# A change to a kernel

A Trainium2 kernel in Tile. Each change is traced through the code before it is run; then its result is given, and at the end why.

## The reference

~~~python
import numpy as np
import jax
import jax.numpy as jnp
def _softmax(x, axis=-1):
    return jax.nn.softmax(x, axis=axis)
def _gelu(x):
    return jax.nn.gelu(x, approximate=True)
def _silu(x):
    return jax.nn.silu(x)
def _sigmoid(x):
    return jax.nn.sigmoid(x)
def _layernorm(x, axis=-1, eps=1e-5):
    m = jnp.mean(x, axis=axis, keepdims=True)
    v = jnp.var(x, axis=axis, keepdims=True)
    return (x - m) / jnp.sqrt(v + eps)
def _scatter_add(tgt, idx, src, axis=0):
    return tgt.at[idx].add(src)
def _segment_sum(src, seg, n):
    return jax.ops.segment_sum(src, seg, n)
kernel_name = 'mk_adj_resnorm_d2_adj_512_050c91'
def setup_inputs(seed: int = 0):
    np.random.seed(seed)
    _w = jnp.asarray
    def _rec_inputs():
        import jax
        import jax.numpy as jnp
        _gk = jax.random.key(seed)
        x = -0.0002928 + 1 * jax.random.normal(jax.random.fold_in(_gk, 1), (3327, 512), jnp.float32)
        _a = jax.random.bernoulli(jax.random.fold_in(_gk, 2), 0.00961827, (3327, 3327))
        _af = _a.astype(jnp.float32)
        adj = _af
        return x, adj
    x, adj = _rec_inputs()
    def _L0_gnn_setup():
        import jax, jax.numpy as jnp
        import numpy as np
        N = 8192
        D = 512
        L = 2
        NEG_SLOPE = 0.01
        def _gat_layer(x, W, adj):
            proj = x @ W
            Wh, Ws = jnp.split(proj, 2, axis=-1)
            scores = Wh @ Ws.T
            a = jax.nn.softmax(scores, axis=-1) * adj
            out = a @ Wh
            out = out + x
            return jax.nn.leaky_relu(out, NEG_SLOPE)
        key = jax.random.key(seed)
        k1, k2, k3 = jax.random.split(key, 3)
        inputs = jax.random.normal(k1, (N, D), dtype=jnp.float32)
        adj = jax.random.randint(k2, (N, N), 0, 2).astype(jnp.float32)
        W_stack = jax.random.normal(k3, (L, D, 2 * D), dtype=jnp.float32) * (1.0 / np.sqrt(D))
        return {'inputs': inputs, 'adj': adj, 'W_stack': W_stack}
    _L0_gnn_all = _L0_gnn_setup()
    _L0_gnn_in = {k: v for k, v in _L0_gnn_all.items() if k in ('W_stack', )}
    del _L0_gnn_all
    def _L1_gnn_setup():
        import jax, jax.numpy as jnp
        import numpy as np
        def _bin_sign(v):
            return jnp.sign(v)
        def _bin_sign_z(v):
            return jnp.maximum(jnp.sign(v), 0.0)
        key = jax.random.key(seed)
        k1, k2, k3 = jax.random.split(key, 3)
        N, D_IN, D_OUT = (8192, 512, 512)
        x = jax.random.normal(k1, (N, D_IN), dtype=jnp.float32)
        support = jax.random.uniform(k2, (N, N), dtype=jnp.float32)
        weight = jax.random.normal(k3, (D_OUT, D_IN), dtype=jnp.float32)
        return {'x': x, 'support': support, 'weight': weight}
    _L1_gnn_all = _L1_gnn_setup()
    _L1_gnn_in = {k: v for k, v in _L1_gnn_all.items() if k in ('weight', )}
    del _L1_gnn_all
    return {
        "x": x,
        "adj": adj,
        "L0_gnn_W_stack": _L0_gnn_in["W_stack"],
        "L1_gnn_weight": _L1_gnn_in["weight"],
    }
def reference(x, adj, L0_gnn_W_stack, L1_gnn_weight):
    import jax
    import jax.numpy as jnp
    def _L0_gnn_ref(inputs, adj, W_stack):
        import jax, jax.numpy as jnp
        import numpy as np
        N = 8192
        D = 512
        L = 2
        NEG_SLOPE = 0.01
        def _gat_layer(x, W, adj):
            proj = x @ W
            Wh, Ws = jnp.split(proj, 2, axis=-1)
            scores = Wh @ Ws.T
            a = jax.nn.softmax(scores, axis=-1) * adj
            out = a @ Wh
            out = out + x
            return jax.nn.leaky_relu(out, NEG_SLOPE)
        x = inputs
        for l in range(W_stack.shape[0]):
            x = _gat_layer(x, W_stack[l], adj)
        return x
    def _L1_gnn_ref(x, support, weight):
        import jax, jax.numpy as jnp
        import numpy as np
        def _bin_sign(v):
            return jnp.sign(v)
        def _bin_sign_z(v):
            return jnp.maximum(jnp.sign(v), 0.0)
        bw = _bin_sign(weight)
        ba = _bin_sign_z(x)
        xw = ba @ bw.T
        out = support @ xw
        return jax.nn.relu(out)
    x = _layernorm(x + _L0_gnn_ref(x, adj, L0_gnn_W_stack), axis=-1)
    x = _layernorm(x + _L1_gnn_ref(x, adj, L1_gnn_weight), axis=-1)
    return x
_drawn_inputs = setup_inputs
def setup_inputs(seed=0):
    import zlib
    import numpy as np
    out = dict(_drawn_inputs(seed))
    spreads = {}
    factors = {}
    for name, (base, spread) in spreads.items():
        noise = np.random.default_rng([zlib.crc32(name.encode()), seed]).standard_normal(out[name].shape)
        drawn = base * np.exp(spread * noise) if base else spread * noise
        out[name] = jnp.asarray(drawn.astype(out[name].dtype))
    for name, factor in factors.items():
        out[name] = (out[name] * factor).astype(out[name].dtype)
    return out
~~~

## The kernel

This version passes the check below. Parts that the changes do not touch are left out, as marked.

~~~python
from contextlib import ExitStack
import concourse.bass as bass
import concourse.tile as tile
from concourse import mybir
from concourse.bass import ts
from concourse.masks import make_identity
from concourse._compat import with_exitstack
F32 = mybir.dt.float32
F16 = mybir.dt.float16
F8 = mybir.dt.float8e4
BF16 = mybir.dt.bfloat16
I32 = mybir.dt.int32
# ... lines 13 to 16 left out
P = 128
# ... lines 18 to 20 left out
HW = CW // 2
# ... lines 22 to 47 left out
):
    nc = tc.nc
    N, D = x.shape
    L = w_stack.shape[0]
# ... lines 52 to 69 left out
    keep = ctx.enter_context(tc.tile_pool(name="keep", bufs=1))
    ring = ctx.enter_context(tc.tile_pool(name="ring", bufs=2))
    ops = ctx.enter_context(tc.tile_pool(name="ops", bufs=2))
    small = ctx.enter_context(tc.tile_pool(name="small", bufs=4))
    ps_ch = ctx.enter_context(tc.tile_pool(name="ps_ch", bufs=3, space=PSUM))
    ps_acc = ctx.enter_context(tc.tile_pool(name="ps_acc", bufs=4, space=PSUM))
    ps_tr = ctx.enter_context(tc.tile_pool(name="ps_tr", bufs=1, space=PSUM))
    LOOK = 2 * NQ + 5
    SBUFS = LOOK + 4
    def slot(shape, dtype, name):
        return ring.tile(shape, dtype, tag="s", bufs=SBUFS, name=name)
# ... lines 81 to 101 left out
    deg = keep.tile([P, NQ, HW], F8, name="deg")
    nc.vector.memset(deg.rearrange("p g i -> p (g i)").bitcast(F32), 0.0)
    dull = keep.tile([P, 2 * HW], F8, name="dull")
# ... lines 105 to 112 left out
    adj_d = tc.dram_tile([NQ, P, NQ, 2, HW], F8, name="adj_d")
# ... lines 114 to 182 left out
    def left_sums(a11, a12, a21, a22, s1, s2, s3, s4, eng=nc.vector):
        return sums_by(
            eng, (s1, a21, a22, ALU.add), (s2, s1, a11, ALU.subtract),
            (s3, a11, a21, ALU.subtract), (s4, a12, s2, ALU.subtract),
# ... lines 187 to 194 left out
        for w, _ in todo:
# ... lines 196 to 205 left out
        at = [
            ((i + 0.5) / len(part), n, do) if callable(do) else (do[0], n, do[1])
            for n, part in enumerate(lists) for i, do in enumerate(part)
        ]
        for _, _, do in sorted(at, key=lambda e: e[:2]):
# ... lines 211 to 235 left out
        at = {n: held[n // 4][:, n % 4] for n in range(6)}
# ... lines 237 to 317 left out
    def sums_w(l):
        wsum_of[l] = ops.tile([P, 4, 2, HD], F32, tag="gb", bufs=1, name=f"wsum_{l}")
# ... lines 320 to 340 left out
    def project(l, pre):
# ... lines 342 to 356 left out
        def transpose_first(lane, pair):
            pool, tag = lane
            if pair == 0:
                xTs[0] = pre.tile([P, KD, CW], F32, tag="xT", bufs=2, name=f"xT_{l}_0")
# ... lines 361 to 369 left out
        def transpose_x_begin(c):
            xTs[c] = pre.tile([P, KD, CW], F32, tag="xT", bufs=2, name=f"xT_{l}_{c}")
# ... lines 372 to 379 left out
        wa = pre.tile([P, KD, D], F32, tag="wa", bufs=1, name=f"wa_{l}")
# ... lines 381 to 395 left out
        m = pre.tile([P, KD, D], F32, tag="m", bufs=1, name=f"m_{l}")
        if l == 0:
            m_of[l] = [m[:, 0:2], m[:, 2:4]]
        msum = pre.tile([P, 4, 2, HD], F32, tag="msum", bufs=1, name=f"msum_{l}")
# ... lines 400 to 565 left out
    def attention(l, att):
# ... lines 567 to 574 left out
        ga = ops.tile([P, 7, 2, HW], F32, tag="ga", bufs=1, name=f"ga_{l}")
        gb = ops.tile([P, 5, 2, HW], F32, tag="gb", bufs=1, name=f"gb_{l}")
# ... lines 577 to 629 left out
        def quad_scores(c, i):
            mine = halves_of(c)
            w = len(mine) * P
            for q in (2 * i, 2 * i + 1):
                for g in mine:
                    sc[g, q] = slot([P, 2, HW], F32, f"s_{l}_{g}_{q}")
            lo, hi = mine[0], mine[-1]
# ... lines 637 to 642 left out
            def fresh(n):
                at[n] = att.tile([P, w], F32, tag=n, bufs=1, name=f"q{n}_{l}_{c}_{i}")
# ... lines 645 to 673 left out
            for r, b, name in (
                (11, "P", "c10"), (8, "Q", "c21"), (23, "P", "c11"), (14, "Q", "c31"),
                (22, "Q", "u2"), (1, "P", "c30"), (25, "Q", "u3"), (20, "R", "c01"),
                (4, "P", "c20"), (13, "R", "c00"),
            ):
                got.append((place[r] + 0.03, lambda b=b, name=name: keep_as(b, name)))
            for r, b, name, other in (
                (16, "R", "c10", "c10"), (12, "P", "c31", "c31"), (9, "R", "c11", "c11"),
                (21, "Q", "c10", "c10"), (7, "P", "c00", "c00"), (24, "S", "u3", "u3"),
                (6, "P", "c01", "c01"), (5, "Q", "c01", "c01"), (15, "S", "c20", "c20"),
                (18, "P", "c21", "c21"), (2, "Q", "c11", "c11"), (10, "T", "c21", "c21"),
                (17, "V", "c30", "c30"), (0, "T", "c31", "c31"),
            ):
                got.append((
                    place[r] + 0.082, lambda name=name, b=b, other=other: out(name, b, other)
                ))
            got += [
                (place[21] + 0.09, lambda: seed("Q", "u2")),
                (place[6] + 0.09, lambda: more("c30")),
                (4.2, lambda: more("c00")),
            ]
            tops = [(g, q) for q in (2 * i, 2 * i + 1) for g in mine]
            for n, (g, q) in enumerate(tops):
                place_ = ((4.79, 5.49, 5.79, 6.49) if i < NQ // 2 - 1 else (4.35, 4.79, 5.35, 5.79))[n]
                got.append((place_, lambda g=g, q=q: maximum(g, q)))
            for at_, do in got:
                k = int(at_ // 1)
                early.setdefault(v + k, []).append((at_ - k, do))
        def maximum(i, q):
            t = sc[i, q]
            if q == NQ - 1 and pad:
                nc.vector.tensor_scalar(
                    t[:, 1], t[:, 1], there[:, 0:1], there[:, 1:2], ALU.mult, ALU.add
                )
            if q == 1:
                top[i] = att.tile([P, 2, HW], F32, tag=f"top{i % 2}", bufs=1,
                                  name=f"top_{l}_{i}")
                nc.vector.tensor_tensor(top[i], sc[i, 0], t, ALU.max)
            elif q > 1:
                nc.vector.tensor_tensor(top[i], top[i], t, ALU.max)
        def scores(c, q, s):
            if dense(c) and q // 2 in quads:
                if (q % 2, s) == (0, 0):
                    quad_scores(c, q // 2)
                return []
            mine = halves_of(c)
            if s == 0:
                for i in mine:
                    sc[i, q] = slot([P, 2, HW], F32, f"s_{l}_{i}_{q}")
            w = len(mine) * P
            lo, hi = sc[mine[0], q][:, :, :w], sc[mine[-1], q][:, :, HW - w :]
            c11, c21, c12, c22 = lo[:, 0], lo[:, 1], hi[:, 0], hi[:, 1]
            def copied(name, bank):
                ch[name] = att.tile([P, w], F32, tag=name, bufs=1, name=f"{name}_{l}_{c}_{q}")
                nc.scalar.copy(ch[name], ch[bank])
            def z1():
                product(c, q, "Z", A11, B11, True)
                ch["X"] = ps_ch.tile([P, w], F32, tag="ch", name=f"pX_{l}_{c}_{q}")
                nc.scalar.copy(ch["X"], ch["Z"])
            def y5():
                product(c, q, "Y", S1, T1, True)
                copied("p5", "Y")
            def z6():
                product(c, q, "Z", S2, T2, False)
                copied("u2", "Z")
            def y3():
                product(c, q, "Y", S4, B22, False)
            def add12():
                nc.vector.tensor_tensor(c12, ch["Y"], ch["u2"], ALU.add)
            def z7():
                product(c, q, "Z", S3, T3, False)
            def add22():
                nc.vector.tensor_tensor(c22, ch["Z"], ch["p5"], ALU.add)
            def x2():
                product(c, q, "X", A12, B21, False)
                nc.scalar.copy(c11, ch["X"])
            def z4():
                product(c, q, "Z", A22, T4, False)
                nc.scalar.copy(c21, ch["Z"])
            if s == 1:
# ... lines 754 to 760 stand in the diff
                    for i, plan in zip(mine, plans):
                        for (n, at), do in zip(plan, column_max(i)):
                            early.setdefault(v + n, []).append((at, do))
            if s == 0:
                return [(0.06, z1), (0.31, y5), (0.56, z6), (0.81, y3), (0.94, add12)]
            return [
                (0.02, z7), (0.15, add22), (0.35, x2), (0.68, z4),
            ] + [(0.62, lambda i=i: maximum(i, q)) for i in mine[1:]]
        def column_max(g):
            w = HW // B
            part = small.tile([P, w], F32, tag="mxq", bufs=1, name=f"mxq_{l}_{g}")
            quad = small.tile([P, P // B, w], F32, tag="mx4", bufs=1, name=f"mx4_{l}_{g}")
            whole = small.tile([P, w], F32, tag="mx", bufs=1, name=f"mx_{l}_{g}")
            t = top[g]
            folded, turned = t[:, 0], t[:, 1]
            copy = nc.vector.tensor_copy if g < 1 else nc.scalar.copy
            def offsets():
                off[g] = att.tile([P, HW], F32, tag="off", bufs=1, name=f"off_{l}_{g}")
                return off[g]
            def fold():
                nonlocal folded
                if g % 2:
                    folded = att.tile([P, HW], F32, tag="fold", bufs=1, name=f"fold_{l}_{g}")
                nc.vector.tensor_tensor(folded, t[:, 0], t[:, 1], ALU.max)
            def turn():
                nonlocal turned
                if g % 2:
                    turned = offsets()
                nc.vector.transpose(turned, folded)
                nc.vector.reduce_max(
                    part, turned.rearrange("p (r u) -> p r u", u=B), axis=AX.X
                )
            def across():
                for a in range(P // B):
                    copy(quad[:B, a], part[ts(a, B)])
                nc.vector.reduce_max(
                    whole[:B], quad[:B].rearrange("p a r -> p r a"), axis=AX.X
                )
            def along():
                for a in range(1, P // B):
                    copy(whole[ts(a, B)], whole[:B])
            def back():
                to = off[g] if g % 2 else offsets()
                nc.vector.transpose(
                    to.rearrange("p (r u) -> p r u", u=B),
                    whole.unsqueeze(2).to_broadcast([P, w, B]),
                )
                if half_cols(g)[1] < HW:
                    nc.vector.memset(to[:, half_cols(g)[1] :], -FAR)
            return fold, turn, across, along, back
        def load_adj(g, q):
            i0, n = half_cols(g)
            at = att.tile([P, 2, HW], F32, tag="adj", bufs=4, name=f"adj_{l}_{g}_{q}")
            adj[g, q] = at
            def some(j, m, w=HW):
                k = j * N + i0
                if k + m * N <= N * N:
                    return adjT.rearrange("j i -> (j i)")[k : k + m * N].rearrange(
                        "(j i) -> j i", i=N
                    )[:, :w]
                return adjT[j : j + m, i0 : i0 + w]
            j1, j2 = 2 * q * P, (2 * q + 1) * P
            r = rows(2 * q + 1)
            if r == P:
                nc.sync.dma_start(
                    out=at, in_=some(j1, 2 * P).rearrange("(a p) i -> p a i", p=P)
                )
                return
            nc.sync.dma_start(out=at[:, 0], in_=some(j1, P))
            cut = r - r % 16
            nc.sync.dma_start(out=at[:cut, 1], in_=some(j2, cut))
            nc.sync.dma_start(out=at[cut : r - 1, 1], in_=some(j2 + cut, r - 1 - cut))
            nc.sync.dma_start(out=at[r - 1 : r, 1, :n], in_=some(j2 + r - 1, 1, n))
            if n < HW:
                nc.sync.dma_start(out=at[r - 1 : r, 1, n:], in_=some(j2 + r - 2, 1)[:, n:])
            nc.sync.dma_start(out=at[r:, 1], in_=some(j2, P - r))
        def spread(g):
            nc.scalar.copy(beside[l][:, 0], off[g])
        def shift(g, q):
            s = sc[g, q]
            at = beside[l][:, 0:1]
            nc.vector.tensor_tensor(s, s, at.to_broadcast([P, 2, HW]), ALU.subtract)
        def exponential(g, q):
            if q == 0:
                total[g] = att.tile([P, 2, HW], F32, tag="total", name=f"total_{l}_{g}")
                nc.scalar.activation(total[g], sc[g, q], AF.Exp)
            nc.scalar.activation(sc[g, q], sc[g, q], AF.Exp)
        def running(g, q):
            if q > 0:
                nc.vector.tensor_tensor(total[g], total[g], sc[g, q], ALU.add)
        def masked(g, q):
            s = sc[g, q]
            nc.vector.tensor_tensor(s, s, adj[g, q], ALU.mult)
# ... lines 854 to 860 stand in the diff
            for a in range(2):
                nc.gpsimd.tensor_tensor(deg[:, g], deg[:, g], adj[g, q][:, a], ALU.add, saturate=False)
        def keep_blocks(g, q):
            nc.gpsimd.dma_start(out=adj_d[g][:, q], in_=adj.pop((g, q, "b")))
        def exact(g, q):
            at = adj.pop((g, q))
            i = g * NQ + q
            at = at.rearrange("p a i -> p (a i)")
            nc.vector.scalar_tensor_tensor(
                dull, at, 0.0, at, ALU.is_gt, ALU.not_equal, accum_out=cnt[:, i : i + 1],
                saturate=False,
            )
        def sums(g, q, s):
            t = att.tile([P, 3, P], F32, tag="as", bufs=3, name=f"as_{l}_{g}_{q}")
            a11, a21, a12, a22 = s[:, 0, :P], s[:, 0, P:], s[:, 1, :P], s[:, 1, P:]
            s2, s3, s4 = (t[:, i] for i in range(3))
            nc.gpsimd.tensor_tensor(s3, a11, a21, ALU.subtract)
            nc.gpsimd.tensor_tensor(a21, a21, a22, ALU.add)
            nc.gpsimd.tensor_tensor(s2, a21, a11, ALU.subtract)
            nc.gpsimd.tensor_tensor(s4, a12, s2, ALU.subtract)
            asum[g, q] = a11, a12, s2, s3, a21, s4, a22
        def load_ws(g, q):
            t = att.tile([P, 4, HD], F32, tag="ws", bufs=WS, name=f"ws_{l}_{g}_{q}")
            nc.sync.dma_start(out=t, in_=ws_d[l][q])
            ws[g, q] = t
        def values(g, q):
            sc.pop((g, q))
            a = asum.pop((g, q))
            t = ws.pop((g, q))
            w = wh[q]
            b = w[:, 0], w[:, 1], t[:, 1], t[:, 2], t[:, 0], w[:, 2], t[:, 3]
            if q == 0:
                acc[g] = [
                    ps_acc.tile([P, 2, HD], F32, tag="acc", name=f"acc_{l}_{g}_{i}")
                    for i in range(4)
                ]
            def one(i):
                nc.tensor.matmul(
                    acc[g][i // 2][:, i % 2], a[i], b[i],
                    start=(q == 0 and i % 2 == 0), stop=(q == NQ - 1), skip_group_check=True,
                )
            got = [((i + 0.5) / 7, lambda i=i: one(i)) for i in range(7)]
            if q == NQ - 1:
                got += [
                    (at, lambda i=i: take_out(g, i))
                    for i, at in ((1, 0.34), (3, 0.59), (5, 0.91), (6, 1.06))
                ]
            return got
        def take_out(g, i):
            def s(name):
                out_[name] = att.tile([P, HD], F32, tag=f"o{name}", bufs=1,
                                      name=f"o{name}_{l}_{g}")
                return out_[name]
            if i == 1:
                out_[g] = [
                    ring.tile([P, D], F32, tag="h", name=f"h_{l}_{t}") for t in half_tiles(g)
                ]
            lo, hi = (out_.get(g) or (None, None))
            if i == 1:
                nc.scalar.copy(s("p1"), acc[g][0][:, 0])
                nc.vector.tensor_tensor(lo[:, :HD], acc[g][0][:, 1], out_["p1"], ALU.add)
            elif i == 3:
                nc.vector.tensor_tensor(s("u2"), acc[g][1][:, 0], out_["p1"], ALU.add)
                nc.vector.tensor_tensor(s("u3"), acc[g][1][:, 1], out_["u2"], ALU.add)
            elif i == 5:
                c12 = lo[:, HD:]
                nc.vector.tensor_tensor(c12, acc[g][2][:, 0], out_["u2"], ALU.add)
                nc.vector.tensor_tensor(hi[:, HD:], acc[g][2][:, 0], out_["u3"], ALU.add)
                nc.vector.tensor_tensor(c12, acc[g][2][:, 1], c12, ALU.add)
            elif i == 6:
                nc.vector.tensor_tensor(hi[:, :HD], acc[g][3][:, 0], out_["u3"], ALU.add)
        def finish(g):
            sm = total[g][:, 0]
            nc.gpsimd.tensor_tensor(sm, sm, total[g][:, 1], ALU.add)
            pz = beside[l][:, 1].rearrange("p (i r) -> p i r", i=2)
            rz = small.tile([P, 2], F32, tag="rz", name=f"rz_{l}_{g}")
            hs = out_.pop(g)
            mine = half_tiles(g)
            held = {}
            def norm():
# ... lines 941 to 944 left out
            def fetch(i):
                t = mine[i]
# ... lines 947 to 951 left out
            def scaled(i):
                r = rows(mine[i])
# ... lines 954 to 957 left out
            def leaky(i):
                hh = hs[i]
                r = rows(mine[i])
# ... lines 961 to 963 left out
            def stored(i):
                t, hh = mine[i], hs[i]
# ... lines 966 to 975 left out
            def statistics(i):
                t, hh = mine[i], hs[i]
# ... lines 978 to 981 left out
            def signs(i):
                t, hh = mine[i], hs[i]
                r = rows(t)
                top_ = att.tile([P, HD], F16, tag="op1", bufs=1, name=f"ba_{t}")
# ... lines 986 to 988 left out
                if g < SOON:
                    to = att.tile([P, HD], F16, tag="ou2", bufs=1, name=f"pk_{t}")
# ... lines 991 to 1041 left out
                early.setdefault(n1 - 4 + n, []).append((0.95, lambda n=n: load_h(n)))
        else:
            end = len(ahead) - LOOK
            parts = []
            for i in range(2 * KD):
                h, t = divmod(i, KD)
                early[end - 22 + 2 * i] = [(0.9, lambda h=h, t=t: load_w_laid(l + 1, h, t))]
                early.setdefault(end - 6 + i, []).append(
                    (0.75, lambda h=h, t=t: turn_w(l + 1, h, t))
                )
            def begin_m():
                m_of[l + 1] = [
                    ops.tile([P, 2, D], F32, tag="xs", name=f"m{e}_{l + 1}") for e in range(2)
                ]
            early[end + 3] = [(0.9, lambda: load_w(l + 1, 0))]
            n = len(steps) - end - 3
            early[end + 2] = [(0.2, begin_m)]
            for i, do in enumerate(product_m(l + 1, ch_lane)):
                early.setdefault(end + 3 + i * n // (KD * KD), []).append(
                    (0.3 + 0.4 * (i % 2), do)
                )
            early.setdefault(end + 7, []).append((0.6, lambda: parts.extend(sums_w(l + 1))))
            def turn_first(a):
                if a == 0:
                    x_first[l + 1] = ops.tile(
                        [P, KD, CW], F32, tag="ga", bufs=1, name=f"xT_{l + 1}_0"
                    )
                turn_x(x_first[l + 1], a, laid.pop(0))
            def load_first(a):
                laid.append(slot([P, P // B, P], F32, f"xr_{l + 1}_{a}"))
                load_laid(nc.sync, laid[-1], x1_d[ts(a, P), :], P)
            def keys_of_first(a):
                of, todo = key_sums(l + 1, a, a, x_first[l + 1])
                run(todo)
                keys_first[l + 1, a] = of, []
            laid, n = [], len(steps)
            for a in range(CT):
                early.setdefault(n - 9 + a, []).append((0.9, lambda a=a: load_first(a)))
                early.setdefault(n - 4 + a // 2, []).append((0.45, lambda a=a: turn_first(a)))
            for a in range(CT // 2):
                early.setdefault(n - 2, []).append((0.6 + a / 10, lambda a=a: keys_of_first(a)))
            for i in range(4):
                early.setdefault(end + 7 + i, []).append((0.65, lambda: parts.pop(0)()))
        first = NQ * (NQ - 3) - 4
        mine = [i for i, e in enumerate(steps) if e[1] % L == l]
        late = [i for i in mine if i >= first][::-1]
        alone = list(range(11 - LOOK, -2, 2))
        room = [i for i, e in enumerate(steps[:first]) if e[1] % L != l and 3 <= e[1] < 10]
        places = alone + [
            room[n * len(room) // (len(late) - len(alone))] for n in range(len(late) - len(alone))
        ]
        blocks = {i: steps[i] for i in mine if i < first}
        blocks.update({i: steps[j] for i, j in zip(places, late)})
        later, after = [], []
        for v in range(-LOOK - 4, len(steps)):
            u = v + LOOK
            if 0 <= v + WS - 1 < len(steps):
                load_ws(*steps[v + WS - 1])
            if 0 <= v + 4 < len(steps):
                load_adj(*steps[v + 4])
            if v + 4 in blocks and (v + 4 < 0 or blocks[v + 4] != steps[v + 4]):
                load_adj(*blocks[v + 4])
            if 0 <= u + 2 < len(ahead):
                c, q, h = ahead[u + 2]
                if h == 0:
                    load_xs(c, q)
            if u == -4:
                load_gs(0, 0, 7)
            c, i = divmod(u, 2 * NQ)
            if 0 <= c < NC - 1 and 22 <= i < 25:
                load_gs(c + 1, 2 * i - 44, 1 if i == 24 else 2)
            if dense(c) and i == 0 and quads:
                for n, at, do in query_sums(c):
                    early.setdefault(v + n, []).append((at, do))
            work, after = after, []
            if 0 <= c < NC - 1 and i == 2 * NQ - 1:
                work += [
                    (at, lambda c=c, n=n: load_gs(c + 1, n)) for n, at in ((5, 0.43), (6, 0.8))
                ]
            if 0 <= v + 3 < len(steps):
# ... lines 1122 to 1134 stand in the diff
                    (0.6, lambda: narrow(*of)), (0.61, lambda: degrees(*of)),
                    (0.66, lambda: exact(*of)),
                ]
                after.append((0.5, lambda of=of: keep_blocks(*of)))
            if later and (last or v + 2 not in blocks or len(later) > 5 - v % NQ // 2):
                work += [(0.8, later.pop(0))]
            if 0 <= u < len(ahead):
                work += scores(*ahead[u])
            if v >= 0:
                work += values(*steps[v])
            work += early.get(v, [])
            for _, do in sorted(work, key=lambda e: e[0]):
                do()
            if v >= 0 and steps[v][1] == NQ - 1:
                later += finish(steps[v][0])
            if last:
                load_products(v)
        if not last:
            for do in later:
                do()
            return
        some = part(1, 0, EARLY) + part(2, 0, EARLY)
        for n, do in enumerate(later):
            do()
            for e in some[20 * n : 20 * n + 20]:
                aggregate(*e)
        finale(att)
    JL = 4
    NS = -(-NQ // JL)
    SOON = NQ - 3
    EARLY = NQ - 1
    pk, ah, po, whole = {}, {}, {}, {}
    def packed(t):
        return pk[t // 4][:, t % 4]
    def load_products(v):
        n = v - NQ * SOON - NQ
        if n == -1:
            for j in (5, 6):
                pk[j] = slot([P, 4, HD], F16, f"pk_{j}")
            if rows(NT - 1) < P:
                nc.gpsimd.memset(packed(NT - 1), 0.0)
        if 0 <= n < SOON:
            if n % 2 == 0:
                pk[n // 2] = pk.get(n // 2) or slot([P, 4, HD], F16, f"pk_{n // 2}")
            a = n % 2 * 2
            nc.sync.dma_start(
                out=pk[n // 2][:, a : a + 2], in_=pk_d[:, 2 * n : 2 * n + 2]
            )
        n = v - NQ * (NQ - 2) - 5
        if 0 <= n < NS:
            load_aggregate(0, n)
        n = v - NQ * NQ + 3 * NS
        if 0 <= n < 3 * NS:
            load_aggregate(1 + n // NS, n % NS)
    def part(g, lo, hi):
        if g == NQ - 1:
            return [(g, p, a, e) for e in range(2) for p in range(lo, hi) for a in range(2)]
        return [(g, p, a, e) for p in range(lo, hi) for a in range(2) for e in range(2)]
    def load_aggregate(g, s):
        n = min(JL, NQ - s * JL)
        t = slot([P, JL, 2, HW], F8, f"ahl_{g}_{s}")
        nc.sync.dma_start(out=t[:, :n], in_=adj_d[g][:, s * JL : s * JL + n])
        for p in range(n):
            ah[g, s * JL + p] = t[:, p]
    def aggregate(g, p, a, e):
        if (p, a, e) == (0, 0, 0):
            pool, tag = tr_lane if g % 4 == 3 else ch_lane
            if g == NQ - 1:
                po[g] = [pool.tile([P, HW], F32, tag=tag, name=f"agg_{g}_{k}") for k in range(2)]
            else:
                whole[g] = pool.tile([P, 2, HW], F32, tag=tag, name=f"agg_{g}")
                po[g] = [whole[g][:, 0], whole[g][:, 1]]
        begin = (p, a) == (0, 0) and (e == 0 or g == NQ - 1)
        nc.tensor.matmul(
            po[g][e], packed(2 * p + a)[:, ts(e, P)], ah[g, p][:, a],
            start=begin, stop=(p, a) == (NQ - 1, 1), skip_group_check=True,
        )
    r_of, h_of, pw, out_of, late = {}, {}, {}, {}, {}
    def constants(lo, hi):
        if lo == 0:
            late["nmr"] = small.tile([P, NT], F32, tag="nmr", bufs=1, name="nmr")
            late["near"] = small.tile([P, 1], F32, tag="near", bufs=1, name="near")
# ... lines 1217 to 1232 left out
    def checks_of():
        def exact_all():
            late["bad"] = small.tile([P, 2], F32, tag="bad", bufs=1, name="bad")
# ... lines 1236 to 1249 left out
        def across():
            flag = small.tile([1, 1], F32, tag="flag", bufs=1, name="flag")
            late["flag"] = small.tile([1, 1], I32, tag="flag_i", bufs=1, name="flag_i")
# ... lines 1253 to 1258 left out
    def finale(att):
# ... lines 1260 to 1328 left out
        work = [(3.6, lambda: cut(2)), (3.72, lambda: part_two(2))]
        for g in range(3, NQ):
            todo = part(g, 0, NQ)
            work += [
# ... lines 1333 to 1335 left out
            if g + 1 < NQ:
                work += [
                    (g + s / NS, lambda g=g, s=s: load_aggregate(g + 1, s)) for s in range(NS)
                ]
            if g < g0:
                work += [(g + 1.0, lambda g=g: cut(g)), (g + 1.06, lambda g=g: part_two(g))]
        for t in range(NT):
            at = first + gap * t
            at = {NT - 6: NQ - 1.46, NT - 4: NQ - 0.52, NT - 3: NQ - 0.38}.get(t, at)
            if t % 2 == 0 and t >= 6:
                work.append((at - 2.0, lambda t=t: load_h(t // 2)))
            if t >= 4:
                work.append((min(at - 1.0, g0), lambda t=t: standard(t)))
            if t < NT - 2:
                work += [
# ... lines 1351 to 1355 left out
        work += [
# ... lines 1357 to 1360 left out
        work.append((g0 - 1.4, lambda: flagged.append(
            nc.values_load(late["flag"][0:1, 0:1], min_val=0, max_val=2 * CW)
        )))
        for _, do in sorted(work, key=lambda e: e[0]):
# ... lines 1365 to 1377 left out
        with cmp.Else():
            for t in range(NT):
# ... lines 1380 to 1408 left out
                h = h_of[t] = att.tile([P, D], F32, tag="adj", bufs=4, name=f"hf_{t}")
# ... lines 1410 to 1414 left out
    for l in range(L):
        with tc.tile_pool(name=f"pre{l}", bufs=1, reuse_waits="tile") as pre:
            with tc.manual_schedule():
                project(l, pre)
        with tc.tile_pool(name=f"att{l}", bufs=2, reuse_waits="tile") as att:
# ... lines 1420 to 1447 left out
~~~

## The check

Each version is built for the chip and then run in the instruction-level simulator with its race detector on. The run must end, and the outputs must be finite and agree with the reference within bounds. A version can fail by a data race, a semaphore race, a deadlock, NaN or inf, wrong values, a read of memory that it has not written, or a refusal by the build. The simulator fills memory that was never written with NaN and refuses most reads of bytes that still belong to an earlier tile. Tile gives a tile its slot at its first write; tiles of one tag take their slots in the order in which the code first writes them, while other ready work may be reordered; a deadlock over slots is found when the kernel is built.

## Change 1, to the kernel above

~~~diff
--- before.py
+++ after.py
@@ -754,7 +754,7 @@
                 after.append((-0.05, lambda: maximum(mine[0], q)))
                 if q == NQ - 1:
                     plans = [
-                        ((1, -0.04), (1, 0.2), (1, 0.6), (2, 0.16), (2, 0.17)) if mine[0] == 0
+                        ((1, -0.04), (1, 0.2), (1, 0.97), (2, 0.16), (2, 0.17)) if mine[0] == 0
                         else ((1, -0.04), (1, 0.2), (1, 0.7), (2, 0.02), (2, 0.3)),
                         ((2, 0.68), (5, 0.83), (6, 0.83), (7, 0.83), (8, 0.83)),
                     ]
@@ -854,7 +854,7 @@
             sums(g, q, s)
         def narrow(g, q):
             t = adj[g, q, "b"] = att.tile(
-                [P, 2, HW], F8, tag="adj_b", bufs=2, name=f"ab_{l}_{g}_{q}"
+                [P, 2, HW], F8, tag="adj_b", bufs=3, name=f"ab_{l}_{g}_{q}"
             )
             nc.scalar.copy(t, adj[g, q], saturate=False)
         def degrees(g, q):
@@ -1122,13 +1122,12 @@
                 s3 = steps[v + 3]
                 if not any(s3):
                     work.append((-0.02, lambda: spread(0)))
-                at = 0.12 if v >= 0 else 0.33 if v < -2 else 0.45
-                work += [(0.0, lambda: shift(*s3)), (at, lambda: exponential(*s3))]
+                work += [(0.25, lambda: shift(*s3)), (0.75, lambda: exponential(*s3))]
                 if s3[1] == NQ - 1 and s3[0] + 1 < NQ:
                     work.append((0.9, lambda: spread(s3[0] + 1)))
             if 0 <= v + 2 < len(steps):
                 s2 = steps[v + 2]
-                work += [(0.2, lambda: running(*s2)), (0.48, lambda: masked(*s2))]
+                work += [(0.475, lambda: running(*s2)), (0.48, lambda: masked(*s2))]
             if v + 2 in blocks:
                 of = blocks[v + 2]
                 work += [
~~~

### Trace

1. Hunks in order.
 - Column-maximum plan for `mine[0] == 0`: `across` moves from (1, 0.6) to (1, 0.97). It touches `mxq`, `mx4` and `mx`.
 - `adj_b`: `bufs` goes 2 to 3, F8 `[P, 2, HW]`.
 - `shift` of `steps[v+3]` moves from 0.0 to 0.25, and `exponential` from 0.12/0.33/0.45 to 0.75. They touch `sc`, `beside[l][:, 0]` and `total`.
 - `running` of `steps[v+2]` moves from 0.2 to 0.475. It touches `total` and `sc`.

2. Sizes. N = 3327 gives 26 row tiles of 128, so NQ = 13 pairs and LOOK = 2*13+5 = 31. The HW columns match `t.rearrange` and two tiles per half, so HW = 256.

3. Does the late `across` still precede its readers? Chunk 0 has u from 0 to 25. The last trip, s = 1 and q = 12, is u = 25, so v = -6. The plan then puts `fold` at v = -5 key -0.04, `turn` at -5 key 0.2, `across` at -5 key 0.97, `along` at -4 key 0.16 and `back` at -4 key 0.17. `part` is written at 0.2 and read at 0.97; `whole[:B]` is written at 0.97 and read at 0.16 of the next step. The chain keeps its order.

4. Could another half take `mxq`, `mx4` or `mx` (one slot each) in the gap? Half 1 uses (2, 0.68) for `fold`, which is v = -4, then `turn` at v = -1. Those come after `back(0)`, so no tile of half 1 is written between the moved lines. `top[0]` shares the tag `top0` with `top[2]`, whose first write lies in `quad_scores` near v = -5+4 = -1, or later still on the plain path. The last read of `turned` is in `turn` at -5. Closed.

5. Is `off[0]` ready for the shift? `spread(0)` runs at v = -3 (`steps[0]` = (0,0)) with key -0.02, after `back(0)` at -4. `shift(0,0)` follows at 0.25. It reads what `spread` wrote.

6. Does a later `spread` overtake a delayed `shift`? At v+3 = (0,12), v = 9: `shift` 0.25, `exponential` 0.75, `spread(1)` 0.9. The last read of the old offsets is at 0.25, before the overwrite at 0.9. The next `shift(1,0)` at v = 10, key 0.25, sees the new ones. `off[1]` comes from `back` at (8), v = 2, well before 9. The 0.75 stays under 0.9, and `exponential` does not read `beside` anyway.

7. Does the late `exponential` still precede `running` and `masked`? For index k, `exponential` is at step k-3 key 0.75, `running` at k-2 key 0.475, `masked` at k-2 key 0.48. First trip k = 0: -3, then -2. Middle k = 13 (q = 0): `total[1]` is written at 10 key 0.75, and `running(1,1)` for k = 14 comes at 12. Last k = 168: 165, then 166. `running` must read the unmasked exponentials; 0.475 < 0.48 keeps it first, though by a narrow margin, and sorting uses the key alone, with distinct values here. `s3` and `s2` are bound late but run within the same trip.

8. Within `exponential` at q = 0, `total` is taken from `sc` before `sc` is overwritten, and both are on the Scalar engine. Their dependencies on the Vector `shift` are tracked by Tile. The `total` tag has two slots: `total[g]` is first written at 13g-3, and `total[g-2]` is consumed after `finish(g-2)` at 13g-14, through `later`. The write only moves later in its step, so no slot wait turns backward.

9. Does `maximum` read shifted scores? It reads `sc` far ahead, before the plan that builds `off`; `shift` only moved later, so this gap widens.

10. Could slots deadlock? `s` slots are released by `values` at step v, and the producers `masked` and `sums` stay at v-2 key 0.48. `adj` slots are released by `masked`, `narrow`, `degrees` and `exact`, all unmoved. Every release a slot waits for stays earlier in written order; no queue waits on its own later instruction.

11. A further slot only loosens reuse. It adds 2*256 = 512 bytes per partition. The total cannot be formed, since many allocations are left out; the growth is small.

12. PSUM: `beside[l][:, 1]` is used by `norm`, whose lines are left out. `shift` and `spread` are on `[:, 0]`, and Tile serializes same-bank pairs of two engines within a tensor. New operands: none; engines and shapes are unchanged.

13. Weighing: the changes re-time work inside steps and keep each writer before its reader. The riskiest new access is `running` reading `sc` at 0.475, closed by `masked` at 0.48 and by `exponential` one step earlier. The only residue is 512 bytes of SBUF. The forecast is a pass.

Verdict before the run: it passes the check (chance of passing: 90 in 100).

### Result

The version passed the check. It also gave the right result on a Trainium2 chip.

## Why change 1 passed

A near version produced NaN or inf:

~~~text
NonfiniteError: rz_1_0_12586 has 126 nonfinite elements, 98.4375%
~~~

From that version to this one:

~~~diff
--- before.py
+++ after.py
@@ -1128,5 +1128,5 @@
             if 0 <= v + 2 < len(steps):
                 s2 = steps[v + 2]
-                work += [(0.56, lambda: running(*s2)), (0.48, lambda: masked(*s2))]
+                work += [(0.475, lambda: running(*s2)), (0.48, lambda: masked(*s2))]
             if v + 2 in blocks:
                 of = blocks[v + 2]
~~~

The riskiest line is `(0.475, lambda: running(*s2)), (0.48, lambda: masked(*s2))`. `running` adds `sc[g, q]` into `total[g]`, the softmax denominator. `masked` overwrites the same tile with `tensor_tensor(s, s, adj[g, q], ALU.mult)` and then calls `sums`, which rewrites `a21` in place. The reference masks after the softmax, so the denominator needs the unmasked exponentials. The list is sorted by key and both keys run in the same trip, so 0.475 before 0.48 is the order in which the code writes them, and Tile keeps the later write behind the read. `exponential` for the same block ran one trip earlier, at 0.75.

The near version put `running` at 0.56, after `masked`. From q = 1 on, the total then took masked values. Only the q = 0 block, copied by `activation(total[g], sc[g, q], AF.Exp)`, stayed unmasked. With adjacency near 0.96 % ones, the largest exponential of a row is usually masked away, and the rest likely underflow, so the sum is zero. The message fits: 126 of the 128 elements of one column of `rz_1_0` are nonfinite, likely the reciprocal of a zero sum in layer 1. The lines of `norm` that fill `rz` are left out. The deciding rule comes from the code: sum before mask.

The trace in hindsight. The forecast was right. Step 7 decided it: it states that `running` must read unmasked exponentials and closes on 0.475 < 0.48. The near version's failure at 0.56 confirms that this order is needed.

False in step 4: the first write of `top[2]` "near v = -5+4 = -1, or later still on the plain path". `top` is created at q == 1. On the quad path that is key 5.79 from v = -5, so trip 0; on the plain path `after` gives trip -1, which is earlier. Both follow the last read at -5.

Step 12 places `beside` in PSUM on left-out lines. Step 11 rests on a space total that is not printed; the pass settles that doubt for the build.

To carry over. When keys in a sorted work list move, check each pair that shares a tile within one trip: a reader that needs the old contents, such as a softmax sum, must keep a smaller key than the in-place mask that overwrites them.
